# A change to a kernel

A Trainium2 kernel in raw Bass for eight cores. Each change is traced through the code before it is run; then its result is given, and at the end why.

## The inputs

From the reference program:

~~~python
kernel_name = 'mk_seq_postln_d1_jaxref_2048_55da3d'
~~~

The reference program's inputs, by name, type and shape, before any split over the cores:

~~~text
L0_attn_hidden_states: float32 [2, 8192, 2048]
L0_attn_wq_a: float32 [1536, 2048]
L0_attn_q_norm_w: float32 [1536]
L0_attn_wq_b: float32 [3072, 1536]
L0_attn_wkv_a: float32 [576, 2048]
L0_attn_kv_norm_w: float32 [512]
L0_attn_wkv_b: float32 [4096, 512]
L0_attn_wo: float32 [2048, 2048]
L0_ffn_w_gate: int8 [2048, 8192]
L0_ffn_w_up: int8 [2048, 8192]
L0_ffn_w_down: int8 [8192, 2048]
L0_ffn_s_gate: float32 [8192]
L0_ffn_s_up: float32 [8192]
L0_ffn_s_down: float32 [2048]
~~~

## The kernel

This version passes the check below. Parts that the changes do not touch are left out, as marked.

~~~python
import contextlib
import numpy as np
import ml_dtypes
import concourse.bass as bass
import concourse.mybir as mybir
from concourse.bass_utils import run_bass_kernel_spmd
F32 = mybir.dt.float32
BF16 = mybir.dt.bfloat16
I8 = mybir.dt.int8
AF = mybir.ActivationFunctionType
ALU = mybir.AluOpType
AX = mybir.AxisListType
P = 128
B = 2
S = 8192
T = 2048
H = 2048
NH = 16
QL = 1536
KVL = 512
DN = 128
DR = 64
DV = 128
DQ = DN + DR
INTER = 8192
SCALE = float(1.0 / np.sqrt(DQ))
RMS_EPS = 1e-6
LN_EPS = 1e-5
B_OFF = 50.0
N_CORES = 8
NKS = S // P
# ... lines 32 to 34 left out
class Pool:
    def __init__(self, nc):
        self.nc = nc
        self.stack = contextlib.ExitStack()
    def sb(self, name, shape, dtype):
        return self.stack.enter_context(self.nc.sbuf_tensor(name, shape, dtype))
    def ps(self, name, shape, dtype):
        return self.stack.enter_context(self.nc.psum_tensor(name, shape, dtype))
    def free(self):
        self.stack.close()
@contextlib.contextmanager
def fresh_semaphores(nc):
    before = nc.snapshot_sems()
# ... lines 48 to 50 left out
def turn(n, slots):
    return 16 * (n // slots + 1)
def declare(nc):
    d = Tensors()
    def given(name, shape, dtype):
        return nc.dram_tensor(name, shape, dtype, kind="ExternalInput").ap()
    def spilled(name, shape, dtype):
        return nc.dram_tensor(name, shape, dtype, kind="Internal").ap()
# ... lines 59 to 64 left out
    d.wkvb = given("wkvb", [NH, P, 4, 256], F32)
# ... lines 66 to 73 left out
    d.sd = given("sd", [1, H], F32)
    d.cosk = given("cosk", [P, NKS, 32], BF16)
    d.sink = given("sink", [P, NKS, 32], BF16)
    d.cosq = given("cosq", [P, NQT, NH, 32], F32)
    d.sinq = given("sinq", [P, NQT, NH, 32], F32)
    d.ident = given("ident", [P, P], F32)
    d.qfn = spilled("qfn_sp", [NH, P, T], BF16)
    d.qfp = spilled("qfp_sp", [NQT, DR, NH, P], BF16)
    d.ao = spilled("attn_sp", [NH, P, T], BF16)
    d.h1 = spilled("h1_sp", [NQT, P, H], F32)
    d.h1t = spilled("h1t_sp", [NQT, P, H], BF16)
    d.out = nc.dram_tensor("out", [T, H], F32, kind="ExternalOutput").ap()
    return d
# ... lines 87 to 138 stand in the diff
    qnw_bc = m.sb("qnw_bc", [P, QL], F32)
    qnw_row = m.sb("b_qnw", [1, QL], F32)
    wqa = m.sb("wqa_sb", [P, 16, QL], BF16)
    xw = [m.sb(f"b_xw{i}", [P, H], BF16) for i in range(3)]
# ... lines 143 to 147 left out
    ql_ps = [m.ps(f"ql_ps{i}", [P, 512], F32) for i in range(2)]
    trx_ps = [m.ps(f"trx_ps{i}", [P, 2048], BF16) for i in range(2)]
    trb_ps = m.ps("trb_ps", [P, QL], BF16)
    x_ld = [nc.alloc_semaphore(f"b_x_ld{i}") for i in range(3)]
    w_ld = nc.alloc_semaphore("b_w_ld")
# ... lines 153 to 159 left out
    s_add = nc.alloc_semaphore("b_s_add")
# ... lines 161 to 165 left out
    def pool(g):
        g.dma_start(wqa[:], d.wqa.rearrange("a p b -> p a b")).then_inc(w_ld, 16)
# ... lines 168 to 173 left out
    def pe(t):
        def x_transpose(i):
            t.wait_ge(x_ld[i % 3], turn(i, 3))
            if i >= 2:
                t.wait_ge(xcp, i - 1)
            for c in range(16):
                mm = t.transpose(trx_ps[i % 2][:, c * P:(c + 1) * P],
                                 xw[i % 3][:, c * P:(c + 1) * P], k.ident[:])
            mm.then_inc(xtr, 1)
        def q_transpose(i):
# ... lines 184 to 186 left out
            for j in range(12):
                mm = t.transpose(trb_ps[:, j * P:(j + 1) * P],
# ... lines 189 to 362 left out
    def act(sc):
        for h in range(NH):
            if h >= 2:
                sc.wait_ge(qn_st[h % 2], turn(h - 2, 2))
            for w in range(4):
                n = 4 * h + w
                sc.wait_ge(qnm, n + 1)
                sc.copy(qfnb[h % 2][:, w * 512:(w + 1) * 512], qn_ps[n % 2][:]).then_inc(qne, 1)
# ... lines 371 to 400 left out
def stage_kv(nc, d, k, kv_c, k_pe):
# ... lines 402 to 418 left out
    w_ld = nc.alloc_semaphore("a_w_ld")
# ... lines 420 to 427 left out
    sqd = nc.alloc_semaphore("a_sqd")
    lnd = nc.alloc_semaphore("a_lnd")
# ... lines 430 to 432 left out
    tok = nc.alloc_semaphore("a_tok")
# ... lines 434 to 498 left out
    def act(sc):
        def x_copy(i):
            sc.wait_ge(xtr, i + 1)
            if i >= 3:
                sc.wait_ge(kvm, i - 2)
            sc.copy(xT[i % 3][:], tr_ps[place["x", i] % 2].ap().rearrange(
                "p (c f) -> p c f", c=16)).then_inc(xcp, 1)
        x_copy(0)
        x_copy(1)
        for i in range(NKS):
            if i + 2 < NKS:
                x_copy(i + 2)
            sc.wait_ge(kvm, i + 1)
            if i >= 1:
                sc.wait_ge(scl, i)
            sc.activation(sqj[:], kv_ps[i % 2][:, 0:512], AF.Square,
                          accum_out=stat[:, 0:1]).then_inc(sqd, 1)
            sc.wait_ge(sqd, i + 1)
            sc.activation(stat[:, 1:2], stat[:, 0:1], AF.Ln,
                          bias=k.eps_r[:, 0:1], scale=1.0 / KVL).then_inc(lnd, 1)
            sc.wait_ge(lnd, i + 1)
            sc.activation(stat[:, 2:3], stat[:, 1:2], AF.Exp, scale=-0.5).then_inc(rstd, 1)
    def dve(v):
        def kv_copy(i):
            half = tr_ps[place["t", i] % 2]
            at = i * P
# ... lines 525 to 528 left out
            v.tensor_copy(k_pe[DR:P, at:at + P], half.ap()[0:DR, 4 * P:5 * P]).then_inc(tcp, 1)
        v.wait_ge(n_mm, 1)
        v.tensor_copy(kvw_bc[:], kv_ps[0][:, 0:512]).then_inc(n_cp, 1)
        for i in range(NKS):
# ... lines 533 to 542 left out
            v.tensor_scalar(tmpf[:], kv_ps[i % 2][:, 0:512], stat[:, 2:3], None,
                            ALU.mult).then_inc(scl, 1)
# ... lines 545 to 550 left out
            v.tensor_tensor(rope[3][:], pe_in[:, 1, :], cos, ALU.mult).then_inc(r_b, 1)
            v.wait_ge(scl, i + 1)
            v.tensor_tensor(kvtok[i % 2][:], tmpf[:], kvw_bc[:], ALU.mult)
# ... lines 554 to 556 left out
        kv_copy(NKS - 1)
    pool(nc.gpsimd)
    sync(nc.sync)
    pe(nc.tensor)
    act(nc.scalar)
# ... lines 562 to 879 stand in the diff
    pe(nc.tensor)
    act(nc.scalar)
    dve(nc.vector)
    nc.all_engine_barrier()
    m.free()
def stage_out(nc, d, k):
    m = Pool(nc)
    ao = m.sb("d_ao", [P, NH, T], BF16)
    wot = m.sb("wot_sb", [P, 16, H], BF16)
    xo = [m.sb(f"d_xo{i}", [P, H], F32) for i in range(2)]
# ... lines 890 to 908 left out
    lnd = nc.alloc_semaphore("d_lnd")
# ... lines 910 to 938 left out
    def pe(t):
        def transpose(i):
# ... lines 941 to 943 left out
            for c in range(16):
                mm = t.transpose(trd_ps[:, c * P:(c + 1) * P],
# ... lines 946 to 964 left out
    def act(sc):
        for i in range(NQT):
            b = i % 2
            sc.wait_ge(res, 2 * i + 2)
            if i >= 1:
                sc.wait_ge(msq, 2 * i)
                sc.wait_ge(ssq, i)
            sc.activation(sqj[:], h1b[b][:], AF.Square, accum_out=stat[:, 2:3]).then_inc(ssq, 1)
            sc.wait_ge(msq, 2 * i + 2)
            sc.activation(stat[:, 3:4], stat[:, 6:7], AF.Ln, bias=k.eps_l[:, 0:1],
                          scale=1.0 / H).then_inc(lnd, 1)
            sc.wait_ge(lnd, i + 1)
            if i >= 1:
                sc.wait_ge(h1d, i)
            sc.activation(stat[:, 4:5], stat[:, 3:4], AF.Exp, scale=-0.5).then_inc(rstd, 1)
            sc.wait_ge(h1d, i + 1)
            if i >= 2:
                sc.wait_ge(htr, i - 1)
            sc.copy(h1bf[b][:], h1b[b][:]).then_inc(cast, 1)
    def dve(v):
# ... lines 985 to 989 left out
        for i in range(NQT):
            b = i % 2
            for half in range(2):
# ... lines 993 to 998 left out
                part = slice(half * 1024, (half + 1) * 1024)
# ... lines 1000 to 1003 left out
            v.reduce_sum(stat[:, 0:1], h1b[b][:], axis=AX.X).then_inc(ssum, 1)
# ... lines 1005 to 1007 left out
            v.tensor_scalar(stat[:, 1:2], stat[:, 0:1], 1.0 / H, None, ALU.mult).then_inc(mean, 1)
            v.wait_ge(mean, i + 1)
            v.tensor_tensor(stat[:, 5:6], stat[:, 1:2], stat[:, 0:1], ALU.mult).then_inc(msq, 1)
# ... lines 1011 to 1019 left out
            v.tensor_scalar(h1b[b][:], h1b[b][:], stat[:, 4:5], None, ALU.mult).then_inc(h1d, 1)
# ... lines 1021 to 1030 left out
def stage_ffn(nc, d, k):
    NTT = T // 512
    m = Pool(nc)
# ... lines 1034 to 1039 left out
    h1r = [m.sb(f"e_h1r{i}", [P, H], F32) for i in range(2)]
    ob = [m.sb(f"e_ob{i}", [P, H], F32) for i in range(2)]
# ... lines 1042 to 1047 stand in the diff
    ht_ld = [nc.alloc_semaphore(f"e_ht_ld{i}") for i in range(2)]
    gu_ld = [nc.alloc_semaphore(f"e_gu_ld{i}") for i in range(2)]
# ... lines 1050 to 1055 stand in the diff
    dnm = nc.alloc_semaphore("e_dnm")
    scd = nc.alloc_semaphore("e_scd")
# ... lines 1058 to 1062 left out
    lnd = nc.alloc_semaphore("e_lnd")
# ... lines 1064 to 1087 left out
    def sync(s):
# ... lines 1089 to 1091 left out
                            d.h1t[tt * 4 + j].rearrange("p (c f) -> p c f", c=16)
                            ).then_inc(ht_ld[tt % 2], 16)
# ... lines 1094 to 1099 stand in the diff
            if tt + 1 < NTT:
                if tt >= 1:
                    s.wait_ge(gum, 64 * tt)
                ht_load(tt + 1)
            for pp in range(2):
                pr = tt * 2 + pp
# ... lines 1106 to 1108 left out
                for j in range(2):
                    n = pr * 2 + j
                    s.wait_ge(outd, n + 1)
                    s.dma_start(d.out[n * P:(n + 1) * P, :], ob[j][:]).then_inc(o_st[j], 16)
# ... lines 1113 to 1118 stand in the diff
                it = tt * 64 + iw
                t.wait_ge(gu_ld[it % 2], 2 * turn(it, 2))
# ... lines 1121 to 1126 left out
                for c in range(16):
                    mm = t.matmul(u_ps[it % 2][:], uw[it % 2][:, c, :], h1t[tt % 2][:, c, :],
                                  start=(c == 0), stop=(c == 15))
                mm.then_inc(gum, 1)
            for sw in range(4):
                pp = sw // 2
                n_sw = tt * 4 + sw
                for g2 in range(32):
                    n = n_sw * 32 + g2
# ... lines 1136 to 1141 stand in the diff
                        ic = g2 * 2 + i2
                        for j in range(2):
                            tok = slice((pp * 2 + j) * P, (pp * 2 + j + 1) * P)
                            t.matmul(d_ps[j][:, 0:512], fuse[:, ic, tok],
                                     wd[n % 5][:, i2, 0:512], start=(ic == 0), stop=(ic == 63))
                            mm = t.matmul(d_ps[j][:, 512:1024], fuse[:, ic, tok],
                                          wd[n % 5][:, i2, 512:1024],
                                          start=(ic == 0), stop=(ic == 63))
                    mm.then_inc(dnm, 1)
    def act(sc):
        for tt in range(NTT):
            for iw in range(64):
                it = tt * 64 + iw
                sc.wait_ge(gum, it + 1)
                if it >= 2:
                    sc.wait_ge(fsd, it - 1)
                sc.activation(silu[it % 2][:], g_ps[it % 2][:], AF.Silu,
                              scale=k.sg[:, iw:iw + 1]).then_inc(sld, 1)
            for n in range(tt * 4, tt * 4 + 4):
                sc.wait_ge(cen, n + 1)
                if n >= 1:
                    sc.wait_ge(ssq, n)
                    sc.wait_ge(lnd, n)
                sc.activation(sqj[:], oc[:], AF.Square, accum_out=stat[:, 2:3]).then_inc(ssq, 1)
                sc.wait_ge(ssq, n + 1)
                sc.activation(stat[:, 3:4], stat[:, 2:3], AF.Ln, bias=k.eps_l[:, 0:1],
                              scale=1.0 / H).then_inc(lnd, 1)
                sc.wait_ge(lnd, n + 1)
                if n >= 1:
# ... lines 1171 to 1176 stand in the diff
                v.wait_ge(sld, it + 1)
                if iw == 0 and tt >= 1:
                    v.wait_ge(dnm, 128 * tt)
                v.scalar_tensor_tensor(fuse[:, iw, :], u_ps[it % 2][:], k.su[:, iw:iw + 1],
                                       silu[it % 2][:], ALU.mult, ALU.mult).then_inc(fsd, 1)
            for pp in range(2):
                pr = tt * 2 + pp
                for oh in range(2):
                    part = slice(oh * 1024, (oh + 1) * 1024)
                    for j in range(2):
# ... lines 1187 to 1189 left out
                        if oh == 0:
# ... lines 1191 to 1197 stand in the diff
                                     h1r[j][:, part]).then_inc(dev, 1)
                for j in range(2):
# ... lines 1200 to 1203 left out
                    v.reduce_sum(stat[:, 0:1], ob[j][:], axis=AX.X).then_inc(ssum, 1)
# ... lines 1205 to 1207 left out
                    v.tensor_scalar(stat[:, 1:2], stat[:, 0:1], 1.0 / H, None,
                                    ALU.mult).then_inc(mean, 1)
# ... lines 1210 to 1217 left out
                    v.tensor_scalar(ob[j][:], oc[:], stat[:, 4:5], None,
                                    ALU.mult).then_inc(outd, 1)
# ... lines 1220 to 1226 left out
def build_program():
    nc = bass.Bass("TRN2", target_bir_lowering=False)
    d = declare(nc)
    keep = Pool(nc)
# ... lines 1231 to 1239 left out
    kv_c = kv.sb("kv_c", [P, 4, S], BF16)
    k_pe = kv.sb("k_pe", [P, S], BF16)
# ... lines 1242 to 1278 left out
    wkvb = np.stack([
        np.ascontiguousarray(
            wkv_bT[:, h * 256:(h + 1) * 256].reshape(4, P, 256).transpose(
                1, 0, 2))
        for h in range(NH)], 0)
# ... lines 1284 to 1294 left out
    ident = np.eye(P, dtype=np.float32)
# ... lines 1296 to 1310 left out
        sd=sd_r, ident=ident,
# ... lines 1312 to 1330 left out
    full = np.stack(outs, 0).reshape(B, S, H)
    return full.astype(np.float32)
~~~

## The check

Each version is built for the chip and then run in the instruction-level simulator with its race detector on. The run must end, and the outputs must be finite and agree with the reference within bounds. A version can fail by a data race, a semaphore race, a deadlock, NaN or inf, wrong values, a read of memory that it has not written, or a refusal by the build. The simulator fills memory that was never written with NaN and refuses most reads of bytes that still belong to an earlier tile. The race detector takes semaphore waits and drains, with what follows from them, as order. Queue order serves between TensorE's matmuls and transposes, except in the row-tile case below; on another engine it does not order a compute instruction's write after an earlier compute instruction's read, whatever the distance. It also counts as data races, when nothing orders them, two engines on one PSUM bank and 32-partition quadrant, reads included; two matmuls from different row tiles of one tiling mode into one bank and quadrant; and two Pool instructions in which different Q7 cores both read or both write the same 16 partitions, the cores being counted from each operand's start partition. A wait on an engine's compute instruction covers its earlier compute instructions. Most reads of SBUF or PSUM bytes last written under another tensor's name are refused, padding included.

## Change 1, to the kernel above

~~~diff
--- before.py
+++ after.py
@@ -87,52 +87,28 @@
 def constants(nc, d, keep):
     k = Tensors()
     k.ident = keep.sb("ident_bf", [P, P], BF16)
-    k.ones_bf = keep.sb("ones_bf", [P, 1], BF16)
-    k.ones_f = keep.sb("ones_f", [P, 1], F32)
     k.onesr_f = keep.sb("onesr_f", [1, P], F32)
-    k.sd_bc = keep.sb("sd_bc", [P, H], F32)
     k.sg = keep.sb("sg_sb", [P, 64], F32)
     k.su = keep.sb("su_sb", [P, 64], F32)
     k.eps_r = keep.sb("eps_r", [P, 1], F32)
     k.eps_l = keep.sb("eps_l", [P, 1], F32)
-    tmp = Pool(nc)
-    sd_row = tmp.sb("c_sd", [1, H], F32)
-    ps = tmp.ps("c_ps", [P, 512], F32)
     s_ident = nc.alloc_semaphore("k_ident")
     s_load = nc.alloc_semaphore("k_load")
-    s_ones = nc.alloc_semaphore("k_ones")
-    s_mm = nc.alloc_semaphore("k_mm")
-    s_cp = nc.alloc_semaphore("k_cp")
     def pool(g):
         g.dma_start(k.ident[:], d.ident).then_inc(s_ident, 16)
+        g.wait_ge(s_ident, 16)
     def sync(s):
-        s.dma_start(sd_row[:], d.sd).then_inc(s_load, 16)
         s.dma_start(k.sg[:], d.sg).then_inc(s_load, 16)
         s.dma_start(k.su[:], d.su).then_inc(s_load, 16)
-    def pe(t):
-        t.wait_ge(s_load, 48)
-        t.wait_ge(s_ident, 16)
-        t.wait_ge(s_ones, 1)
-        for j in range(4):
-            if j >= 1:
-                t.wait_ge(s_cp, j)
-            t.matmul(ps[:], k.onesr_f[:], sd_row[0:1, j * 512:(j + 1) * 512],
-                     start=True, stop=True).then_inc(s_mm, 1)
+        s.wait_ge(s_load, 32)
     def dve(v):
-        v.memset(k.ones_bf[:], 1.0)
-        v.memset(k.ones_f[:], 1.0)
         v.memset(k.eps_r[:], RMS_EPS)
         v.memset(k.eps_l[:], LN_EPS)
-        v.memset(k.onesr_f[:], 1.0).then_inc(s_ones, 1)
-        for j in range(4):
-            v.wait_ge(s_mm, j + 1)
-            v.tensor_copy(k.sd_bc[:, j * 512:(j + 1) * 512], ps[:]).then_inc(s_cp, 1)
+        v.memset(k.onesr_f[:], 1.0)
     pool(nc.gpsimd)
     sync(nc.sync)
-    pe(nc.tensor)
     dve(nc.vector)
     nc.all_engine_barrier()
-    tmp.free()
     return k
 def stage_q_lora(nc, d, k, q_lora):
     m = Pool(nc)
@@ -562,318 +538,434 @@
     dve(nc.vector)
     nc.all_engine_barrier()
     m.free()
+BEHIND = {
+    2: (("kf", 0), ("kf", 1)),
+    6: (("sum", 1),),
+    18: (("kf", 2), ("kf", 3)),
+    34: (("nk", 0), ("kf", 4), ("kf", 5)),
+    50: (("kf", 6), ("kf", 7)),
+    66: (("vv", 0), ("vv", 1)),
+    70: (("sum", 0),),
+    82: (("nk", 1), ("vv", 2), ("vv", 3)),
+    98: (("nq", 0), ("vv", 4), ("vv", 5)),
+    114: (("row", 0), ("vv", 6), ("vv", 7)),
+    122: (("bias", 0),),
+}
+AHEAD = (
+    ("np", 0), ("np", 1), ("kf", 0), ("kf", 1), ("kf", 2), ("kf", 3), ("nk", 0),
+    ("kf", 4), ("kf", 5), ("kf", 6), ("kf", 7), ("nk", 1), ("vv", 0), ("vv", 1), ("vv", 2),
+    ("vv", 3), ("nq", 0), ("vv", 4), ("vv", 5), ("row", 0), ("vv", 6), ("vv", 7), ("bias", 0),
+)
+NST = 2 * NKS
+RING = 3
+def tasks_behind(h, n):
+    out = []
+    for kind, i in BEHIND.get(n, ()):
+        if kind == "sum":
+            if i == 0 or h >= 1:
+                out.append((kind, h - i, i))
+        elif h + 1 < NH:
+            out.append((kind, h + 1, i))
+    return out
+def ring_turns():
+    uses = [(kind, 0, i) for kind, i in AHEAD]
+    for h in range(NH):
+        for n in range(NST):
+            uses.append(("s", h, n))
+            uses += tasks_behind(h, n)
+    uses.append(("sum", NH - 1, 1))
+    return {use: r for r, use in enumerate(uses)}
 def stage_attention(nc, d, k, kv_c, k_pe):
     HF = T // 2
-    NIT = 2 * NKS
     m = Pool(nc)
-    kf = m.sb("kf_sb", [P, S], BF16)
-    vt = m.sb("V_sb", [P, NKS, DV], BF16)
+    kf = [m.sb(f"kf{i}", [P, S], BF16) for i in range(2)]
+    vt = [m.sb(f"V{i}", [P, NKS, DV], BF16) for i in range(2)]
     qfn = [m.sb(f"qfn{i}", [P, T], BF16) for i in range(2)]
     qfp = [m.sb(f"qfp{i}", [P, T], BF16) for i in range(2)]
-    atb = m.sb("at_sb", [P, 4, HF], BF16)
-    sqb = [m.sb(f"sqb{i}", [P, 512], BF16) for i in range(2)]
-    sqp = [m.sb(f"sqp{i}", [DR, 512], BF16) for i in range(2)]
-    rb = m.sb("rb_sb", [P, HF], F32)
-    lac = m.sb("lac_sb", [P, 2, HF], F32)
-    aob = [m.sb(f"aob{i}", [P, T], BF16) for i in range(2)]
-    rl = m.sb("rl_sb", [1, HF], F32)
-    bias = m.sb("bias_sb", [P, 1], F32)
-    mstat = m.sb("mstat", [1, 8], F32)
-    kpe2 = m.sb("kpe2s", [DR, S], BF16)
+    at = m.sb("at_sb", [P, 6, HF], BF16)
+    lac = m.sb("lac_sb", [P, 2 * HF], F32)
+    lsum = m.sb("lsum_sb", [P, HF], F32)
+    avs = m.sb("avs_sb", [P, HF], F32)
+    aob = [m.sb(f"aob{i}", [P, HF], BF16) for i in range(2)]
     wkvb = [m.sb(f"wkvb{i}", [P, 4, 256], BF16) for i in range(2)]
-    scp = [m.ps(f"scp{i}", [P, HF], F32) for i in range(2)]
+    sq = m.sb("sq_sb", [P, 8 * 512], BF16)
+    ident_f = m.sb("c_ident_f", [P, P], F32)
+    ones_p = m.sb("c_ones_p", [P, P], F32)
+    ones_c = m.sb("c_ones_c", [P, 32], BF16)
+    kpm = m.sb("kpm_sb", [P, 4], F32)
+    mst = m.sb("mst_sb", [P, 4], F32)
+    mx = m.sb("mx_sb", [1, 8], F32)
+    bias = m.sb("bias_sb", [P, 2], F32)
+    scp = [m.ps(f"scp{i}", [P, HF], F32) for i in range(RING)]
     avp = m.ps("avp", [P, HF], F32)
-    lp = m.ps("lp", [P, HF], F32)
+    c_ld = nc.alloc_semaphore("c_c_ld")
+    c_set = nc.alloc_semaphore("c_c_set")
     w_ld = [nc.alloc_semaphore(f"c_w_ld{i}") for i in range(2)]
     q_ld = [nc.alloc_semaphore(f"c_q_ld{i}") for i in range(2)]
     o_st = [nc.alloc_semaphore(f"c_o_st{i}") for i in range(2)]
-    kpq = nc.alloc_semaphore("c_kpq")
-    kfm = nc.alloc_semaphore("c_kfm")
-    kfe = nc.alloc_semaphore("c_kfe")
+    full = nc.alloc_semaphore("c_full")
+    free = [nc.alloc_semaphore(f"c_free{i}") for i in range(RING)]
     sqd = nc.alloc_semaphore("c_sqd")
-    nrm = nc.alloc_semaphore("c_nrm")
-    mxa = nc.alloc_semaphore("c_mxa")
     mxd = nc.alloc_semaphore("c_mxd")
-    vvm = nc.alloc_semaphore("c_vvm")
-    vve = nc.alloc_semaphore("c_vve")
     rtd = nc.alloc_semaphore("c_rtd")
     bsd = nc.alloc_semaphore("c_bsd")
-    scm = nc.alloc_semaphore("c_scm")
-    exd = nc.alloc_semaphore("c_exd")
     lad = nc.alloc_semaphore("c_lad")
     avm = nc.alloc_semaphore("c_avm")
     aod = nc.alloc_semaphore("c_aod")
-    lrm = nc.alloc_semaphore("c_lrm")
     rcd = nc.alloc_semaphore("c_rcd")
-    bcd = nc.alloc_semaphore("c_bcd")
-    rbd = nc.alloc_semaphore("c_rbd")
     aom = nc.alloc_semaphore("c_aom")
+    ring = ring_turns()
+    def bank(use):
+        return scp[ring[use] % RING]
+    def written(use):
+        return ring[use] + 1
+    def emptied(use):
+        return free[ring[use] % RING], ring[use] // RING + 1
+    def squared(h, i):
+        return 2 + 9 * h + i + 1
+    def added(g):
+        ps, ks = divmod(g, NKS)
+        return 32 * ps + max(ks // 2 - 1, 0) + 1
     def pool(g):
         for h in range(NH):
             if h >= 2:
-                g.wait_ge(vvm, 16 * (h - 1))
+                g.wait_ge(full, written(("vv", h - 2, 7)))
             g.dma_start(wkvb[h % 2][:], d.wkvb[h]).then_inc(w_ld[h % 2], 16)
     def sync(s):
         def q_load(h):
             b = h % 2
             if h >= 2:
-                s.wait_ge(scm, (h - 1) * NIT)
-                s.wait_ge(sqd, 20 * (h - 1))
+                s.wait_ge(full, written(("s", h - 2, NST - 1)))
             s.dma_start(qfn[b][:], d.qfn[h]).then_inc(q_ld[b], 16)
             s.dma_start(qfp[b].ap()[0:DR].rearrange("p (n f) -> p n f", f=P),
                         d.qfp[:, :, h, :].rearrange("n p f -> p n f")).then_inc(q_ld[b], 16)
             s.dma_start(qfp[b].ap()[DR:P].rearrange("p (n f) -> p n f", f=P),
                         d.qfp[:, :, h, :].rearrange("n p f -> p n f")).then_inc(q_ld[b], 16)
-        def o_store(h):
-            s.wait_ge(aom, 2 * h + 2)
-            s.dma_start(d.ao[h], aob[h % 2][:]).then_inc(o_st[h % 2], 16)
+        def o_store(h, qh):
+            s.wait_ge(aom, 2 * h + qh + 1)
+            s.dma_start(d.ao[h][:, qh * HF:(qh + 1) * HF], aob[qh][:]).then_inc(o_st[qh], 16)
+        s.dma_start(ident_f[:], d.ident).then_inc(c_ld, 16)
         q_load(0)
+        q_load(1)
         for h in range(NH):
-            if h + 1 < NH:
+            if h >= 1:
+                o_store(h - 1, 1)
+            if h >= 1 and h + 1 < NH:
                 q_load(h + 1)
+            o_store(h, 0)
+        o_store(NH - 1, 1)
+        for b in range(2):
+            s.wait_ge(o_st[b], 16 * NH)
+    def pe(t):
+        def room(use):
+            r = ring[use]
+            if r >= RING:
+                t.wait_ge(free[r % RING], r // RING)
+        def key_part(h, i):
+            room(("kf", h, i))
+            if i == 0:
+                t.wait_ge(w_ld[h % 2], turn(h, 2))
+            for half in range(2):
+                at0 = i * 1024 + half * 512
+                for c in range(4):
+                    mm = t.matmul(bank(("kf", h, i))[:, half * 512:(half + 1) * 512],
+                                  wkvb[h % 2][:, c, 0:DN], kv_c[:, c, at0:at0 + 512],
+                                  start=(c == 0), stop=(c == 3))
+            mm.then_inc(full, 1)
+        def value_part(h, i):
+            room(("vv", h, i))
+            for sl in range(8):
+                at0 = (i * 8 + sl) * P
+                for c in range(4):
+                    mm = t.matmul(bank(("vv", h, i))[:, sl * P:(sl + 1) * P],
+                                  kv_c[:, c, at0:at0 + P], wkvb[h % 2][:, c, DN:256],
+                                  start=(c == 0), stop=(c == 3))
+            mm.then_inc(full, 1)
+        def norms_rope(i):
+            room(("np", 0, i))
+            t.wait_ge(c_set, 1)
+            t.wait_ge(sqd, i + 1)
+            for half in range(2):
+                for g in range(4):
+                    at0 = (half * 4 + g) * 512
+                    mm = t.matmul(bank(("np", 0, i))[32 * g:32 * g + 32, half * 512:(half + 1) * 512],
+                                  ones_c[0:DR, :], sq[0:DR, at0:at0 + 512],
+                                  start=True, stop=True, tile_position=(0, 32 * g))
+            mm.then_inc(full, 1)
+        def norms_keys(h, i):
+            room(("nk", h, i))
+            t.wait_ge(sqd, squared(h, 4 * i + 3))
+            for half in range(2):
+                for g in range(4):
+                    at0 = (half * 4 + g) * 512
+                    mm = t.matmul(bank(("nk", h, i))[32 * g:32 * g + 32, half * 512:(half + 1) * 512],
+                                  ones_c[:], sq[:, at0:at0 + 512],
+                                  start=True, stop=True, tile_position=(0, 32 * g))
+            mm.then_inc(full, 1)
+        def norms_queries(h):
+            room(("nq", h, 0))
+            t.wait_ge(sqd, squared(h, 8))
+            for g in range(4):
+                t.matmul(bank(("nq", h, 0))[32 * g:32 * g + 32, 0:512], ones_c[:],
+                         sq[:, g * 512:(g + 1) * 512],
+                         start=True, stop=False, tile_position=(0, 32 * g))
+            for g in range(4):
+                mm = t.matmul(bank(("nq", h, 0))[32 * g:32 * g + 32, 0:512], ones_c[0:DR, :],
+                              sq[0:DR, 2048 + g * 512:2048 + (g + 1) * 512],
+                              start=False, stop=True, tile_position=(0, 32 * g))
+            mm.then_inc(full, 1)
+        def norms_row(h):
+            room(("row", h, 0))
+            t.wait_ge(c_ld, 16)
+            t.wait_ge(mxd, 3 * h + 1)
+            sem, value = emptied(("nq", h, 0))
+            t.wait_ge(sem, value)
+            t.matmul(bank(("row", h, 0))[0:1, 0:P], mst[:, 3:4], ident_f[:], start=True, stop=True)
+            t.matmul(bank(("row", h, 0))[0:1, P:2 * P], mst[:, 2:3], ident_f[:],
+                     start=True, stop=True).then_inc(full, 1)
+        def bound(h):
+            room(("bias", h, 0))
+            t.wait_ge(rtd, 2 * h + 2)
+            t.matmul(bank(("bias", h, 0))[:, 0:1], k.onesr_f[:], mx[0:1, 4:5],
+                     start=True, stop=True).then_inc(full, 1)
+        def row_sums(h, qh):
+            room(("sum", h, qh))
+            t.wait_ge(lad, 32 * (2 * h + qh + 1))
+            for o in (0, 512):
+                mm = t.matmul(bank(("sum", h, qh))[:, o:o + 512], ones_p[:], lsum[:, o:o + 512],
+                              start=True, stop=True)
+            mm.then_inc(full, 1)
+        def task(kind, h, i):
+            if kind == "kf":
+                key_part(h, i)
+            elif kind == "vv":
+                value_part(h, i)
+            elif kind == "np":
+                norms_rope(i)
+            elif kind == "nk":
+                norms_keys(h, i)
+            elif kind == "nq":
+                norms_queries(h)
+            elif kind == "row":
+                norms_row(h)
+            elif kind == "bias":
+                bound(h)
+            else:
+                row_sums(h, i)
+        def scores(h, n):
+            qh, ks = divmod(n, NKS)
+            q0, b, use = qh * HF, h % 2, ("s", h, n)
+            for o in (0, 512):
+                t.matmul(bank(use)[:, o:o + 512], kf[b][:, ks * P:(ks + 1) * P],
+                         qfn[b][:, q0 + o:q0 + o + 512], start=True, stop=False)
+            t.matmul(bank(use)[:, 0:512], k_pe[0:DR, ks * P:(ks + 1) * P],
+                     qfp[b][0:DR, q0:q0 + 512],
+                     start=False, stop=True, tile_position=(0, 0))
+            t.matmul(bank(use)[:, 512:1024], k_pe[DR:P, ks * P:(ks + 1) * P],
+                     qfp[b][DR:P, q0 + 512:q0 + 1024],
+                     start=False, stop=True, tile_position=(DR, 0)).then_inc(full, 1)
+        def weighted(g):
+            h, ks, ps = g // NST, g % NKS, g // NKS
+            t.wait_ge(*emptied(("s", h, g % NST)))
+            if ks == 0 and ps >= 1:
+                t.wait_ge(aod, ps)
+            for o in (0, 512):
+                mm = t.matmul(avp[:, o:o + 512], vt[h % 2][:, ks, :], at[:, g % 6, o:o + 512],
+                              start=(ks == 0), stop=(ks == NKS - 1))
+            if ks == NKS - 1:
+                mm.then_inc(avm, 1)
+        def step(h, n):
+            g = h * NST + n
+            room(("s", h, n))
+            scores(h, n)
+            if g >= 3:
+                weighted(g - 3)
+        for kind, i in AHEAD:
+            task(kind, 0, i)
+        for h in range(NH):
+            for n in range(NST):
+                if n == 0:
+                    t.wait_ge(q_ld[h % 2], 48 * (h // 2 + 1))
+                    sem, value = emptied(("vv", h, 7))
+                    t.wait_ge(sem, value)
+                step(h, n)
+                for kind, to, i in tasks_behind(h, n):
+                    task(kind, to, i)
+        for g in range(NH * NST - 3, NH * NST):
+            weighted(g)
+        row_sums(NH - 1, 1)
+    def act(sc):
+        def evict(kind, h, i):
+            use = (kind, h, i)
+            sc.wait_ge(full, written(use))
+            if kind == "kf":
+                sc.copy(kf[h % 2][:, i * 1024:(i + 1) * 1024], bank(use)[:]).then_inc(emptied(use)[0], 1)
+            else:
+                sc.copy(vt[h % 2][:, i * 8:(i + 1) * 8, :], bank(use).ap().rearrange(
+                    "p (sl f) -> p sl f", sl=8)).then_inc(emptied(use)[0], 1)
+        def root(h):
+            sc.wait_ge(mxd, 3 * h + 3)
+            sc.activation(mx[:, 3:4], mx[:, 2:3], AF.Ln, scale=1.0404).then_inc(rtd, 1)
+            sc.wait_ge(rtd, 2 * h + 1)
+            sc.activation(mx[:, 4:5], mx[:, 3:4], AF.Exp, scale=0.5).then_inc(rtd, 1)
+        def reciprocal(h, qh):
+            use = ("sum", h, qh)
+            ps = 2 * h + qh
+            sc.wait_ge(full, written(use))
+            sc.activation(lsum[:], bank(use)[:], AF.Ln).then_inc(emptied(use)[0], 1)
+            sc.wait_ge(*emptied(use))
+            sc.activation(lsum[:], lsum[:], AF.Exp, scale=-1.0).then_inc(rcd, 1)
+        def step(h, n):
+            use, g = ("s", h, n), h * NST + n
+            sc.wait_ge(full, written(use))
+            if n == 0:
+                sc.wait_ge(bsd, h + 1)
+            if g >= 6:
+                sc.wait_ge(lad, added(g - 6))
+            sc.activation(at[:, g % 6, :], bank(use)[:], AF.Exp, bias=bias[:, h % 2:h % 2 + 1],
+                          scale=SCALE).then_inc(emptied(use)[0], 1)
+        for kind, i in AHEAD:
+            if kind in ("kf", "vv"):
+                evict(kind, 0, i)
+        root(0)
+        for h in range(NH):
+            for n in range(NST):
+                step(h, n)
+                for kind, to, i in tasks_behind(h, n):
+                    if kind in ("kf", "vv"):
+                        evict(kind, to, i)
+                    elif kind == "sum":
+                        reciprocal(to, i)
+                if n == 119 and h + 1 < NH:
+                    root(h + 1)
+        reciprocal(NH - 1, 1)
+    def dve(v):
+        def squares_rope(i):
+            if i >= 1:
+                v.wait_ge(full, written(("np", 0, i - 1)))
+            part = k_pe[0:DR, i * 4096:(i + 1) * 4096]
+            v.tensor_tensor(sq[0:DR, :], part, part, ALU.mult).then_inc(sqd, 1)
+        def squares_keys(h, i):
+            v.wait_ge(*emptied(("kf", h, i)))
+            if i == 0:
+                v.wait_ge(full, written(("nq", h - 1, 0) if h >= 1 else ("np", 0, 1)))
+            if i == 4:
+                v.wait_ge(full, written(("nk", h, 0)))
+            part = kf[h % 2][:, i * 1024:(i + 1) * 1024]
+            v.tensor_tensor(sq[:, (i % 4) * 1024:(i % 4 + 1) * 1024], part, part,
+                            ALU.mult).then_inc(sqd, 1)
+        def squares_queries(h):
+            v.wait_ge(full, written(("nk", h, 1)))
+            v.wait_ge(q_ld[h % 2], 48 * (h // 2 + 1))
+            v.tensor_tensor(sq[:, 0:T], qfn[h % 2][:], qfn[h % 2][:], ALU.mult)
+            v.tensor_tensor(sq[0:DR, T:2 * T], qfp[h % 2][0:DR, :], qfp[h % 2][0:DR, :],
+                            ALU.mult).then_inc(sqd, 1)
+        def most_rope(i):
+            use = ("np", 0, i)
+            v.wait_ge(full, written(use))
+            v.reduce_max(kpm[:, i:i + 1], bank(use)[:], axis=AX.X).then_inc(emptied(use)[0], 1)
+        def most_keys(h, i):
+            use = ("nk", h, i)
+            v.wait_ge(full, written(use))
+            v.reduce_max(mst[:, i:i + 1], bank(use)[:], axis=AX.X).then_inc(emptied(use)[0], 1)
+            if i == 1:
+                v.wait_ge(*emptied(use))
+                v.scalar_tensor_tensor(mst[:, 3:4], mst[:, 0:1], mst[:, 1:2], kpm[:, 2:3],
+                                       ALU.max, ALU.add).then_inc(mxd, 1)
+        def most_queries(h):
+            use = ("nq", h, 0)
+            v.wait_ge(full, written(use))
+            v.reduce_max(mst[:, 2:3], bank(use)[:, 0:512], axis=AX.X).then_inc(emptied(use)[0], 1)
+        def most_row(h):
+            use = ("row", h, 0)
+            v.wait_ge(full, written(use))
+            v.reduce_max(mx[:, 0:2], bank(use).ap()[0:1, 0:2 * P].rearrange(
+                "p (two f) -> p two f", two=2), axis=AX.X).then_inc(mxd, 1)
+            v.wait_ge(mxd, 3 * h + 2)
+            v.tensor_tensor(mx[:, 2:3], mx[:, 0:1], mx[:, 1:2], ALU.mult).then_inc(mxd, 1)
+            v.sem_inc(emptied(use)[0], 1)
+        def bound(h):
+            use = ("bias", h, 0)
+            v.wait_ge(full, written(use))
+            v.tensor_scalar(bias[:, h % 2:h % 2 + 1], bank(use)[:, 0:1], -SCALE, B_OFF,
+                            ALU.mult, ALU.add).then_inc(bsd, 1)
+            v.sem_inc(emptied(use)[0], 1)
+        def add_pair(h, n):
+            g = h * NST + n
+            ps, ks = divmod(g, NKS)
+            if ks == 1:
+                return
+            v.wait_ge(*emptied(("s", h, n)))
+            pair = at.ap()[:, (g - 1) % 6:(g - 1) % 6 + 2, :].rearrange("p two f -> p (two f)")
+            if ks == 3:
+                first = at.ap()[:, (g - 3) % 6:(g - 3) % 6 + 2, :].rearrange("p two f -> p (two f)")
+                if ps >= 1:
+                    v.wait_ge(lad, 32 * ps)
+                v.tensor_tensor(lac[:], first, pair, ALU.add).then_inc(lad, 1)
+            else:
+                v.wait_ge(lad, added(g) - 1)
+                v.tensor_tensor(lac[:], lac[:], pair, ALU.add).then_inc(lad, 1)
+        def close_pass(h, qh):
+            ps = 2 * h + qh
+            v.wait_ge(avm, ps + 1)
+            if ps >= 1:
+                v.wait_ge(aom, ps)
+            v.tensor_copy(avs[:], avp[:]).then_inc(aod, 1)
+            v.wait_ge(lad, 32 * ps + 31)
+            v.tensor_tensor(lsum[:], lac[:, 0:HF], lac[:, HF:2 * HF], ALU.add).then_inc(lad, 1)
+        def out_scale(h, qh):
+            ps = 2 * h + qh
+            v.wait_ge(rcd, ps + 1)
+            v.wait_ge(aod, ps + 1)
             if h >= 1:
-                o_store(h - 1)
-        o_store(NH - 1)
-        for b in range(2):
-            s.wait_ge(o_st[b], 16 * (NH // 2))
-    def pe(t):
-        def norm_k(h, tc):
-            t.wait_ge(sqd, 20 * h + tc + 1)
-            if h + tc >= 1:
-                t.wait_ge(mxd, 21 * h + tc)
-            if tc == 0 and h >= 1:
-                t.wait_ge(rbd, 2 * h - 1)
-            t.matmul(lp[0:1, 0:512], k.ones_bf[:], sqb[tc % 2][:], start=True, stop=False)
-            t.matmul(lp[0:1, 0:512], k.ones_bf[0:DR, :], kpe2[:, tc * 512:(tc + 1) * 512],
-                     start=False, stop=True).then_inc(nrm, 1)
-        def row_sum(h, qh, dst):
-            ph = 2 * h + qh
-            t.wait_ge(lad, (ph + 1) * NKS)
-            t.wait_ge(bsd, h + 1)
-            if qh == 1:
-                t.wait_ge(aod, ph + 1)
-            elif ph >= 1:
-                t.wait_ge(rbd, ph)
-            for o in (0, 512):
-                mm = t.matmul(dst[0:1, o:o + 512], k.ones_f[:], lac[:, qh, o:o + 512],
-                              start=True, stop=True)
-            mm.then_inc(lrm, 1)
-        def row_spread(h, qh, dst):
-            ph = 2 * h + qh
-            t.wait_ge(rcd, 2 * (ph + 1))
-            for o in (0, 512):
-                mm = t.matmul(dst[:, o:o + 512], k.onesr_f[:], rl[0:1, o:o + 512],
-                              start=True, stop=True)
-            mm.then_inc(bcd, 1)
+                v.wait_ge(o_st[qh], 16 * h)
+            v.tensor_tensor(aob[qh][:], avs[:], lsum[:], ALU.mult).then_inc(aom, 1)
+        v.memset(ones_p[:], 1.0)
+        v.memset(ones_c[:], 1.0).then_inc(c_set, 1)
+        squares_rope(0)
+        most_rope(0)
+        squares_rope(1)
+        most_rope(1)
+        v.wait_ge(*emptied(("np", 0, 1)))
+        v.tensor_max(kpm[:, 2:3], kpm[:, 0:1], kpm[:, 1:2]).then_inc(c_set, 1)
+        v.wait_ge(c_set, 2)
+        for i in range(4):
+            squares_keys(0, i)
+        most_keys(0, 0)
+        for i in range(4, 8):
+            squares_keys(0, i)
+        most_keys(0, 1)
+        squares_queries(0)
+        most_queries(0)
+        most_row(0)
+        bound(0)
         for h in range(NH):
-            b = h % 2
-            t.wait_ge(w_ld[b], turn(h, 2))
-            for tc in range(16):
-                n = 16 * h + tc
-                if tc == 1 and h >= 1:
-                    row_sum(h - 1, 1, avp)
-                if tc == 4 and h >= 1:
-                    row_spread(h - 1, 1, avp)
-                if n >= 2:
-                    t.wait_ge(kfe, n - 1)
-                if tc < 2 and h >= 1:
-                    t.wait_ge(exd, NIT * h)
-                for c in range(4):
-                    mm = t.matmul(scp[tc % 2][:, 0:512], wkvb[b][:, c, 0:DN],
-                                  kv_c[:, c, tc * 512:(tc + 1) * 512],
-                                  start=(c == 0), stop=(c == 3))
-                mm.then_inc(kfm, 1)
-                if tc >= 1:
-                    norm_k(h, tc - 1)
-            norm_k(h, 15)
-            for vg in range(16):
-                n = 16 * h + vg
-                if n >= 2:
-                    t.wait_ge(vve, n - 1)
-                if vg < 2:
-                    t.wait_ge(kfe, 16 * h + 16)
-                for sl in range(4):
-                    for c in range(4):
-                        mm = t.matmul(scp[vg % 2][:, sl * P:(sl + 1) * P],
-                                      kv_c[:, c, (vg * 4 + sl) * P:(vg * 4 + sl + 1) * P],
-                                      wkvb[b][:, c, DN:256], start=(c == 0), stop=(c == 3))
-                mm.then_inc(vvm, 1)
-            for qc in range(4):
-                t.wait_ge(sqd, 20 * h + 17 + qc)
-                t.wait_ge(mxd, 21 * h + 16 + qc)
-                t.matmul(lp[0:1, 0:512], k.ones_bf[:], sqb[qc % 2][:], start=True, stop=False)
-                t.matmul(lp[0:1, 0:512], k.ones_bf[0:DR, :], sqp[qc % 2][:],
-                         start=False, stop=True).then_inc(nrm, 1)
-            t.wait_ge(rtd, h + 1)
-            t.wait_ge(mxd, 21 * h + 21)
-            t.matmul(lp[:, 0:1], k.onesr_f[:], mstat[0:1, 5:6],
-                     start=True, stop=True).then_inc(nrm, 1)
-            for j in range(NIT + 2):
-                if j < NIT:
-                    qh, ks = divmod(j, NKS)
-                    q0 = qh * HF
-                    n = h * NIT + j
-                    if n >= 2:
-                        t.wait_ge(exd, n - 1)
-                    if j < 2:
-                        t.wait_ge(vve, 16 * h + 16)
-                    for o in (0, 512):
-                        t.matmul(scp[n % 2][:, o:o + 512], kf[:, ks * P:(ks + 1) * P],
-                                 qfn[b][:, q0 + o:q0 + o + 512], start=True, stop=False)
-                    t.matmul(scp[n % 2][:, 0:512], k_pe[0:DR, ks * P:(ks + 1) * P],
-                             qfp[b][0:DR, q0:q0 + 512],
-                             start=False, stop=True, tile_position=(0, 0))
-                    t.matmul(scp[n % 2][:, 512:1024], k_pe[DR:P, ks * P:(ks + 1) * P],
-                             qfp[b][DR:P, q0 + 512:q0 + 1024],
-                             start=False, stop=True, tile_position=(DR, 0)).then_inc(scm, 1)
-                if j >= 2:
-                    qh, ks = divmod(j - 2, NKS)
-                    n = h * NIT + j - 2
-                    t.wait_ge(exd, n + 1)
-                    if ks == 0 and n >= 1:
-                        t.wait_ge(aod, 2 * h + qh)
-                        if qh == 0:
-                            t.wait_ge(rbd, 2 * h)
-                    for o in (0, 512):
-                        mm = t.matmul(avp[:, o:o + 512], vt[:, ks, :], atb[:, n % 4, o:o + 512],
-                                      start=(ks == 0), stop=(ks == NKS - 1))
-                    if ks == NKS - 1:
-                        mm.then_inc(avm, 1)
-                if j == NKS + 3:
-                    row_sum(h, 0, lp)
-                if j == NKS + 5:
-                    row_spread(h, 0, lp)
-        row_sum(NH - 1, 1, avp)
-        row_spread(NH - 1, 1, avp)
-    def act(sc):
-        def row_recip(h, qh, dst):
-            ph = 2 * h + qh
-            sc.wait_ge(lrm, ph + 1)
-            if ph >= 1:
-                sc.wait_ge(bcd, ph)
-            sc.activation(rl[:], dst[0:1, 0:HF], AF.Ln).then_inc(rcd, 1)
-            sc.wait_ge(rcd, 2 * ph + 1)
-            sc.activation(rl[:], rl[0:1, 0:HF], AF.Exp, scale=-1.0).then_inc(rcd, 1)
-        def row_copy(h, qh, dst):
-            ph = 2 * h + qh
-            sc.wait_ge(bcd, ph + 1)
-            if ph >= 1:
-                sc.wait_ge(aom, ph)
-            sc.copy(rb[:], dst[:, 0:HF]).then_inc(rbd, 1)
-        for h in range(NH):
-            for tc in range(16):
-                n = 16 * h + tc
-                if tc == 1 and h >= 1:
-                    row_recip(h - 1, 1, avp)
-                if tc == 4 and h >= 1:
-                    row_copy(h - 1, 1, avp)
-                sc.wait_ge(kfm, n + 1)
-                if tc < 2 and h >= 1:
-                    sc.wait_ge(scm, NIT * h)
-                sc.copy(kf[:, tc * 512:(tc + 1) * 512], scp[tc % 2][:, 0:512]).then_inc(kfe, 1)
-            sc.wait_ge(mxd, 21 * h + 21)
-            sc.activation(mstat[:, 5:6], mstat[:, 4:5], AF.Sqrt, scale=1.0404).then_inc(rtd, 1)
-            for j in range(NIT):
-                n = h * NIT + j
-                sc.wait_ge(scm, n + 1)
-                if j == 0:
-                    sc.wait_ge(bsd, h + 1)
-                if n >= 4:
-                    sc.wait_ge(lad, n - 3)
-                sc.activation(atb[:, n % 4, :], scp[n % 2][:], AF.Exp,
-                              bias=bias[:, 0:1], scale=SCALE).then_inc(exd, 1)
-                if j == NKS + 3:
-                    row_recip(h, 0, lp)
-                if j == NKS + 5:
-                    row_copy(h, 0, lp)
-        row_recip(NH - 1, 1, avp)
-        row_copy(NH - 1, 1, avp)
-    def dve(v):
-        def max_k(h, tc):
-            v.wait_ge(nrm, 21 * h + tc + 1)
-            if h + tc >= 1:
-                v.wait_ge(mxd, 21 * h + tc)
-            if tc == 0:
-                v.reduce_max(mstat[:, 0:1], lp[0:1, 0:512], axis=AX.X).then_inc(mxd, 1)
-            else:
-                v.reduce_max(mstat[:, 1:2], lp[0:1, 0:512], axis=AX.X).then_inc(mxa, 1)
-                v.wait_ge(mxa, 18 * h + tc)
-                v.tensor_max(mstat[:, 0:1], mstat[:, 0:1], mstat[:, 1:2]).then_inc(mxd, 1)
-        def out_copy(h, qh):
-            ph = 2 * h + qh
-            v.wait_ge(avm, ph + 1)
-            if h >= 2 and qh == 0:
-                v.wait_ge(o_st[h % 2], turn(h - 2, 2))
-            v.tensor_copy(aob[h % 2][:, qh * HF:(qh + 1) * HF], avp[:]).then_inc(aod, 1)
-        def out_scale(h, qh):
-            ph = 2 * h + qh
-            v.wait_ge(rbd, ph + 1)
-            v.wait_ge(aod, ph + 1)
-            half = aob[h % 2][:, qh * HF:(qh + 1) * HF]
-            v.tensor_tensor(half, half, rb[:], ALU.mult).then_inc(aom, 1)
-        for tc in range(16):
-            part = k_pe[0:DR, tc * 512:(tc + 1) * 512]
-            v.tensor_tensor(kpe2[:, tc * 512:(tc + 1) * 512], part, part,
-                            ALU.mult).then_inc(kpq, 1)
-        v.wait_ge(kpq, 16)
-        for h in range(NH):
-            b = h % 2
-            for tc in range(16):
-                if tc == 4 and h >= 1:
+            for n in range(NST):
+                if n % 2:
+                    add_pair(h, n)
+                if n == 63:
+                    close_pass(h, 0)
+                if n == 75:
+                    out_scale(h, 0)
+                if n == 127:
+                    close_pass(h, 1)
+                if n == 11 and h >= 1:
                     out_scale(h - 1, 1)
-                v.wait_ge(kfe, 16 * h + tc + 1)
-                if tc >= 2:
-                    v.wait_ge(nrm, 21 * h + tc - 1)
-                elif h >= 1:
-                    v.wait_ge(nrm, 21 * h)
-                part = kf[:, tc * 512:(tc + 1) * 512]
-                v.tensor_tensor(sqb[tc % 2][:], part, part, ALU.mult).then_inc(sqd, 1)
-                if tc >= 1:
-                    max_k(h, tc - 1)
-            max_k(h, 15)
-            for vg in range(16):
-                v.wait_ge(vvm, 16 * h + vg + 1)
-                v.tensor_copy(vt[:, vg * 4:(vg + 1) * 4, :],
-                              scp[vg % 2].ap()[:, 0:512].rearrange(
-                                  "p (sl f) -> p sl f", sl=4)).then_inc(vve, 1)
-            v.wait_ge(q_ld[b], 48 * (h // 2 + 1))
-            for qc in range(4):
-                v.wait_ge(nrm, 21 * h + 16 + max(qc - 1, 0))
-                pn = qfn[b][:, qc * 512:(qc + 1) * 512]
-                pp = qfp[b][0:DR, qc * 512:(qc + 1) * 512]
-                v.tensor_tensor(sqb[qc % 2][:], pn, pn, ALU.mult)
-                v.tensor_tensor(sqp[qc % 2][:], pp, pp, ALU.mult).then_inc(sqd, 1)
-                v.wait_ge(nrm, 21 * h + 17 + qc)
-                v.wait_ge(mxd, 21 * h + 16 + qc)
-                if qc == 0:
-                    v.reduce_max(mstat[:, 2:3], lp[0:1, 0:512], axis=AX.X).then_inc(mxd, 1)
-                else:
-                    v.reduce_max(mstat[:, 3:4], lp[0:1, 0:512], axis=AX.X).then_inc(mxa, 1)
-                    v.wait_ge(mxa, 18 * h + 15 + qc)
-                    v.tensor_max(mstat[:, 2:3], mstat[:, 2:3], mstat[:, 3:4]).then_inc(mxd, 1)
-            v.wait_ge(mxd, 21 * h + 20)
-            v.tensor_tensor(mstat[:, 4:5], mstat[:, 0:1], mstat[:, 2:3], ALU.mult).then_inc(mxd, 1)
-            if h >= 1:
-                v.wait_ge(exd, NIT * h)
-            v.wait_ge(nrm, 21 * h + 21)
-            v.tensor_scalar(bias[:], lp[:, 0:1], -SCALE, B_OFF, ALU.mult, ALU.add).then_inc(bsd, 1)
-            for j in range(NIT):
-                qh, ks = divmod(j, NKS)
-                n = h * NIT + j
-                ph = 2 * h + qh
-                v.wait_ge(exd, n + 1)
-                if ks == 0:
-                    if ph >= 2:
-                        v.wait_ge(lrm, ph - 1)
-                    v.tensor_copy(lac[:, qh, :], atb[:, n % 4, :]).then_inc(lad, 1)
-                else:
-                    v.wait_ge(lad, n)
-                    v.tensor_tensor(lac[:, qh, :], lac[:, qh, :], atb[:, n % 4, :],
-                                    ALU.add).then_inc(lad, 1)
-                if ks == NKS - 1:
-                    out_copy(h, qh)
-                if j == NKS + 3:
-                    out_scale(h, 0)
+                if h + 1 < NH:
+                    if n in (5, 21, 37, 53):
+                        i = (n - 5) // 8
+                        squares_keys(h + 1, i)
+                        squares_keys(h + 1, i + 1)
+                    if n in (33, 81):
+                        most_keys(h + 1, n // 64)
+                    if n == 85:
+                        squares_queries(h + 1)
+                    if n == 97:
+                        most_queries(h + 1)
+                    if n == 113:
+                        most_row(h + 1)
+                    if n == 121:
+                        bound(h + 1)
         out_scale(NH - 1, 1)
     pool(nc.gpsimd)
     sync(nc.sync)
@@ -1042,6 +1134,8 @@
     oc = m.sb("e_oc", [P, H], F32)
     stat = m.sb("e_stat", [P, 8], F32)
     sqj = m.sb("e_sqj", [P, H], BF16)
+    sd_bc = m.sb("sd_bc", [P, H], F32)
+    sd_row = m.sb("e_sd", [1, H], F32)
     g_ps = [m.ps(f"e_g{i}", [P, 512], F32) for i in range(2)]
     u_ps = [m.ps(f"e_u{i}", [P, 512], F32) for i in range(2)]
     d_ps = [m.ps(f"e_d{i}", [P, 1024], F32) for i in range(2)]
@@ -1050,6 +1144,9 @@
     wd_ld = [nc.alloc_semaphore(f"e_wd_ld{i}") for i in range(5)]
     hr_ld = [nc.alloc_semaphore(f"e_hr_ld{i}") for i in range(2)]
     o_st = [nc.alloc_semaphore(f"e_o_st{i}") for i in range(2)]
+    sd_ld = nc.alloc_semaphore("e_sd_ld")
+    sd_mm = nc.alloc_semaphore("e_sd_mm")
+    sd_cp = nc.alloc_semaphore("e_sd_cp")
     gum = nc.alloc_semaphore("e_gum")
     sld = nc.alloc_semaphore("e_sld")
     fsd = nc.alloc_semaphore("e_fsd")
@@ -1094,6 +1191,7 @@
         def hr_load(pr):
             for j in range(2):
                 s.dma_start(h1r[j][:], d.h1[2 * pr + j]).then_inc(hr_ld[j], 16)
+        s.dma_start(sd_row[:], d.sd).then_inc(sd_ld, 16)
         ht_load(0)
         hr_load(0)
         for tt in range(NTT):
@@ -1113,6 +1211,11 @@
         for j in range(2):
             s.wait_ge(o_st[j], 16 * (NQT // 2))
     def pe(t):
+        t.wait_ge(sd_ld, 16)
+        for o in range(4):
+            mm = t.matmul(d_ps[o // 2][:, (o % 2) * 512:(o % 2 + 1) * 512], k.onesr_f[:],
+                          sd_row[0:1, o * 512:(o + 1) * 512], start=True, stop=True)
+        mm.then_inc(sd_mm, 1)
         for tt in range(NTT):
             t.wait_ge(ht_ld[tt % 2], 64 * (tt // 2 + 1))
             for iw in range(64):
@@ -1136,6 +1239,8 @@
                     if sw == 0:
                         t.wait_ge(fsd, tt * 64 + g2 * 2 + 2)
                     t.wait_ge(wd_ld[n % 5], turn(n, 5))
+                    if n == 0:
+                        t.wait_ge(sd_cp, 1)
                     if g2 == 0 and n_sw >= 1:
                         t.wait_ge(dev, 2 * n_sw)
                     for i2 in range(2):
@@ -1171,6 +1276,10 @@
                     sc.wait_ge(outd, n)
                 sc.activation(stat[:, 4:5], stat[:, 3:4], AF.Exp, scale=-0.5).then_inc(rstd, 1)
     def dve(v):
+        v.wait_ge(sd_mm, 1)
+        v.tensor_copy(sd_bc[:, 0:1024], d_ps[0][:])
+        v.tensor_copy(sd_bc[:, 1024:2048], d_ps[1][:]).then_inc(sd_cp, 1)
+        v.wait_ge(sd_cp, 1)
         for tt in range(NTT):
             for iw in range(64):
                 it = tt * 64 + iw
@@ -1191,7 +1300,7 @@
                             v.wait_ge(hr_ld[j], 16 * (pr + 1))
                             if pr >= 1:
                                 v.wait_ge(o_st[j], 16 * pr)
-                        v.scalar_tensor_tensor(ob[j][:, part], d_ps[j][:], 1.0, k.sd_bc[:, part],
+                        v.scalar_tensor_tensor(ob[j][:, part], d_ps[j][:], 1.0, sd_bc[:, part],
                                                ALU.mult, ALU.mult).then_inc(scd, 1)
                         v.wait_ge(scd, 4 * pr + 2 * oh + j + 1)
                         v.tensor_add(ob[j][:, part], ob[j][:, part],
~~~

### Trace

1. The diff, hunk by hunk.
   - `constants`: drops `ones_bf`, `ones_f`, `sd_bc` and the PE block; adds waits on `s_ident` and `s_load`.
   - Tables: `BEHIND`, `AHEAD`, `ring_turns` fix the order of uses of three PSUM buffers.
   - `stage_attention`: rewritten; `kf`, `vt` doubled, `at` has 6 slots, `scp` 3 buffers, `avp` one; new semaphores `full`, `free[0..2]`; the norms use 32-column tiles.
   - `stage_ffn`: builds `sd_bc` through `d_ps`, with `sd_ld`, `sd_mm`, `sd_cp`.

2. Space in attention, in bytes per partition.
   - `kv_c` 65536 + `k_pe` 16384 = 81920; `kf` and `vt` add 65536: 147456; `qfn`, `qfp` 16384: 163840.
   - `at` 12288, `lac` 8192, `lsum` 4096, `avs` 4096, `aob` 4096, `wkvb` 4096, `sq` 8192: 208896.
   - Small tiles 1160 and printed constants 1288: 211344, under about 208 KiB. Rounding the few tiny tiles to 32 bytes adds about 112.
   - PSUM: 3×2 + 2 = 8 banks. Both fit as far as printed lines show.

3. Constants and FFN. `k.onesr_f` is set before the barrier. In FFN, PE waits `sd_ld` 16 and fills the four banks of `d_ps`; DVE waits `sd_mm` 1, makes two copies, and the second increments `sd_cp`. PE waits `sd_cp` 1 at `n == 0` before the first down matmul, and DVE waits it before using `sd_bc`. Bytes and banks are ordered. Whether left-out lines use `k.ones_bf` cannot be seen.

4. Ring arithmetic. `np` 0, 1 have r = 0, 1; `kf` 0..3 r = 2..5; `nk` 0 r = 6; `nk` 1 r = 11; `nq` r = 16; `row` r = 19; `bias` r = 22; s(0,0) r = 23. `room` for r = 23 waits `free[2] >= 7`, and slot 2 had uses 2, 5, ..., 20, seven of them. PE issues exactly in this order, each use incrementing `full` once, so `written` is right. ACT and DVE both increment a `free` semaphore, but a slot's next use starts only after the previous release, so the count has a single meaning, provided each release truly follows its read.

5. Does the start deadlock? `kf` 1 (r = 3) needs `most_rope(0)`; `nk` 0 needs squares 0..3, which need evictions of r = 2..5. `vv` 2 (r = 14) needs `most_keys(0,1)`. `bias` needs `rtd` 2 from `root(0)`, after the last `vv` eviction and `mxd` 3. All progress.

6. Does a middle trip deadlock? DVE at n = 33 waits for `nk` 0, behind PE step 34; its slot last held s32, and ACT at 32 needs `added(26)`, already done. At n = 63 `close_pass` waits for `weighted(63)` in step 66; ACT up to 69 needs at most `added(63)` = 31, present. At n = 127 it waits for step 2 of the next head, whose bias was made at n = 121. The last head has the tail loop. No cycle.

7. `at` and `lac`. The pass count is 31 adds (ks = 3, 5, ..., 63) plus the fold, 32. `added` gives 1 for ks 0..3, 2 for 4..5, 31 for 63, matching the reads. ACT reusing slot g%6 waits `added(g-6)` and `full` for s(g), which follows `weighted(g-4)`. Pairs start at an even slot, so (g-1)%6+2 never passes 6. Closed.

8. Squares and norms. `squared(h,i)` = 2+9h+i+1 fits eight key squares and one query square per head. Overwrites of `sq` wait for `np`, `nk` 0, `nk` 1 or `nq`. Norm tiles differ in column quadrant g, and the 64-row continuation in `norms_queries` follows the 128-row start on PE. Group max plus rope max is an upper bound, so exp cannot exceed its intent.

9. Other buffers. `kf[h%2]` is refilled after s(h,127) through `full`; `vt` likewise after the last `weighted`. `avs` and `lsum` wait `aom`; `aob[qh]` waits `o_st[qh]` 16h; `q_load` waits the last scores of h-2. `mst` reuse follows the chain `mxd` → PE → `full`, and `mx` reuse the chain `mxd` → ACT → `rtd` → PE → `full`. Closed.

10. The two releases by `sem_inc`. In `most_row` the line `v.wait_ge(mxd, 3 * h + 2)` stands between the PSUM read and the release, so the read has finished. In `bound`:
   `v.tensor_scalar(bias[:, h % 2:h % 2 + 1], bank(use)[:, 0:1], ...).then_inc(bsd, 1)`
   `v.sem_inc(emptied(use)[0], 1)`
   No wait on `bsd` stands between. Is the release a completion signal? The Trainium skill's page "PSUM — Partial Sum Buffer" says semaphore operations are sequencer instructions that wait only for dispatch of earlier engine instructions, so the increment can fire while the read is in flight.

11. Does another wait protect the bank? Head 0: `bias` r = 22 uses slot 1; the next use is s(0,2), r = 25, with `free[1] >= 8`, the very count from that `sem_inc`. PE steps 0 and 1 have no `weighted`, so PE takes no wait derived from `bsd` before s(0,2) writes slot 1; ACT's `bsd` wait reaches PE only with `weighted(0)` at step 3. Later heads: bias follows s122, s125 reuses its slot, and again only `free` stands there. The DVE read at column 0 and the PE write to that bank and quadrants are then unordered.

12. Weighing. Counts, ring and space close; the release in `bound` is the one unordered edge. The residual doubt is whether the detector treats a trailing `sem_inc` as covering the earlier `tensor_scalar`, since a wait on an engine's compute instruction covers its earlier compute instructions. By the dispatch rule it does not, and a data race between DVE's read of the bias bank and PE's score matmul is the forecast.

Verdict before the run: it fails with a data race (chance of passing: 42 in 100).

### Result

The version failed with a data race.

~~~text
PsumBankConflict: PSUM bank conflict (core 0): PE WRITE(scp1) and the earlier DVE READ(scp1) both use PSUM bank 2, partitions 0-31, and nothing orders them: the earlier instruction is DVE instruction #911 and engine PE is only synchronized with DVE instructions through #910.
Prior Instruction I-39443 : DVE TensorScalarPtr out=[dt.float32@bias_sb_set:[[2, 128], [1, 1]]] in=[dt.float32@scp1_set:[[1024, 128], [1, 1]], -0.07216878364870323, 50] op0=AluOpType.mult reverse0=False op1=AluOpType.add reverse1=False apply_transpose=False is_tensor_scalar_addr=False is_scalar_tensor_tensor=False is_tensor_tensor_scan=False negate_second_output=False  update:S[c_bsd]++1
Current Instruction I-10335 :  PE Matmult out=[dt.float32@scp1_set:[[1024, 128], [1, 512]]] in=[dt.bfloat16@qfn0_set:[[2048, 128], [1, 512]], dt.bfloat16@kf0_set+256:[[8192, 128], [1, 128]]] start_tensor_calc=True stop_tensor_calc=False tile_size=(128, 128) tile_position=(0, 0) 
~~~

## Trying a fix

Steps 10 and 11 found this fault. DVE instruction #911 is `bound`'s `tensor_scalar` on `scp1`, with `c_bsd` as its update; PE has DVE only through #910 when its `qfn0`/`kf0` score matmul writes bank 2. The release needs the read's completion; a `bsd` wait before `v.sem_inc` supplies it. `most_row` already waits.

~~~diff
--- before.py
+++ after.py
@@ -890,4 +890,5 @@
             v.tensor_scalar(bias[:, h % 2:h % 2 + 1], bank(use)[:, 0:1], -SCALE, B_OFF,
                             ALU.mult, ALU.add).then_inc(bsd, 1)
+            v.wait_ge(bsd, h + 1)
             v.sem_inc(emptied(use)[0], 1)
         def add_pair(h, n):
~~~

`bsd` gains one per head from this `tensor_scalar` alone, so `h + 1` is exact and reachable without another engine. The release then follows the finished read, and every later use of the slot waits for it through `room`. No count or space changes. The remaining risk is a fault in the rewritten attention or in the new `sd_bc` code that this early stop hid; the printed orders there appear closed. Chance of passing: 85 in 100.

The patched version passed the check.

The pass confirms that a completed `bsd` wait before `v.sem_inc` orders the bias read before the next PE write to that buffer, and that no second fault was hidden; the patched version was not run on a chip. It cures the fault and keeps the whole change. What it gives up is small: in `bound`, DVE now holds its queue until its own `tensor_scalar` completes.

## Why change 1 failed

The deciding rule is in the Trainium skill's page "PSUM — Partial Sum Buffer": sequencer-only instructions, semaphore operations among them, wait only for earlier engine instructions to be dispatched. A completion increment has to ride on the engine instruction itself, or on a later one of that engine, or follow a wait or a drain that covers it. Before the change, `row_sum` waited `bsd` before PE wrote `lp` again. By that page a chip could be harmed too: overlapping accesses raise `PSUM_COLLISION` and can spoil the read.

The trace in hindsight. The forecast was right that the version fails with a data race. Steps 10 and 11 decided it, and the uses 22 and 25 and the count 8 hold on recount.

Step 11 has one false phrase: the `bsd` wait "reaches PE only with `weighted(0)` at step 3". `room` for the `kf` 0 part of head 1, use 26, which PE issues behind step 2, already waits `free[2] >= 8`, the same release by ACT of s(0,0), before step 3 begins. It still comes after s(0,2) is written, so the finding stands.

Step 3 left open the unprinted uses of `k.ones_bf`, and step 2 rested on printed lines for space; that the build went through settles both. The doubt in step 12 is settled as well: the detector did not take the trailing `sem_inc` as covering the earlier read, and the patched version passed once a wait stood between them.

To carry over. When a change frees a buffer with a standalone `sem_inc` after an engine's access, check that a wait on the completion of that access or of a later compute instruction of the same engine, or a drain, stands between the two; `most_row` had one and `bound` had none.
